# A change to a kernel

A Trainium2 kernel in raw Bass. Each change is traced through the code before it is run; then its result is given, and at the end why.

## The inputs

From the reference program:

~~~python
kernel_name = 'mk_decoder_preln_d2_seqx_r4_7573a1'
~~~

The reference program's inputs, by name, type and shape:

~~~text
x: float32 [32, 128, 256]
ctx_1024: float32 [32, 128, 256]
L0_attn_in_proj_w: float32 [512, 256]
L0_attn_in_proj_b: float32 [512]
L0_attn_conv_w: float32 [256, 1, 4]
L0_attn_conv_b: float32 [256]
L0_attn_bc_w: float32 [32, 256]
L0_attn_bc_b: float32 [32]
L0_attn_dt_w: float32 [256, 256]
L0_attn_dt_b: float32 [256]
L0_attn_A_log: float32 [256, 16]
L0_attn_D: float32 [256]
L0_attn_out_w: float32 [256, 256]
L0_attn_out_b: float32 [256]
L0_attn_ln_g: float32 [256]
L0_attn_ln_b: float32 [256]
L0_xattn_Wq: float32 [256, 256]
L0_xattn_Wk: float32 [256, 256]
L0_xattn_Wv: float32 [256, 256]
L0_ffn_norm1_w: float32 [256]
L0_ffn_norm2_w: float32 [256]
L0_ffn_wq: float32 [256, 256]
L0_ffn_wk: float32 [256, 256]
L0_ffn_wv: float32 [256, 256]
L0_ffn_wo: float32 [256, 256]
L0_ffn_router_w: float32 [256, 8]
L0_ffn_sh_gate: float32 [256, 512]
L0_ffn_sh_up: float32 [256, 512]
L0_ffn_sh_down: float32 [512, 256]
L0_ffn_e_gate: float32 [8, 256, 512]
L0_ffn_e_up: float32 [8, 256, 512]
L0_ffn_e_down: float32 [8, 512, 256]
L1_attn_Wi: float32 [256, 256]
L1_attn_bi: float32 [256]
L1_attn_Wh: float32 [256, 256]
L1_attn_bh: float32 [256]
L1_xattn_Wqkv: float32 [256, 768]
L1_xattn_bqkv: float32 [768]
L1_xattn_Wqkv_aux: float32 [256, 768]
L1_xattn_bqkv_aux: float32 [768]
L1_xattn_Wo: float32 [256, 256]
L1_xattn_bo: float32 [256]
L1_xattn_g: float32 [16]
L1_ffn_gate_w: float32 [8, 256]
L1_ffn_balance_bias: float32 [8]
L1_ffn_w1: float32 [8, 512, 256]
L1_ffn_w2: float32 [8, 256, 512]
~~~

## The kernel

This version passes the check below. Parts that the changes do not touch are left out, as marked.

~~~python
import numpy as np
import concourse.bass as bass
from concourse import mybir
from contextlib import ExitStack
F32 = mybir.dt.float32
BF16 = mybir.dt.bfloat16
U32 = mybir.dt.uint32
I32 = mybir.dt.int32
ALU = mybir.AluOpType
ACT = mybir.ActivationFunctionType
AX = mybir.AxisListType
def after(eng, sem, count):
    if not isinstance(count, int) or count > 0:
        eng.wait_ge(sem, count)
# ... lines 15 to 26 left out
    while any(h is not None for h in heads):
# ... lines 28 to 32 left out
        self.eng, self.sem, self.per, self.turn, self.k = eng, sem, per, turn, 0
# ... lines 34 to 43 left out
class Stage:
    def __init__(self, nc, numbers, side=None):
        self.nc, self.stack, self.numbers, self.left, self.side = nc, ExitStack(), numbers, list(numbers), side
    def take(self, name, shape, dtype=F32):
        return self.stack.enter_context(self.nc.sbuf_tensor(name, shape, dtype, side=self.side))
    def sem(self, name):
        return self.stack.enter_context(self.nc.semaphore(name, num=self.left.pop(0)))
    def gpsimd_sem(self, name):
        return self.stack.enter_context(self.nc.semaphore(name, num=self.left.pop()))
    def end(self):
        self.stack.close()
# ... lines 55 to 57 left out
D, L, KD, NS = 256, 128, 2, 16
GS = 4
GT = GS * L
# ... lines 61 to 71 left out
def list_plan(groups):
    early = early_units(groups)
# ... lines 74 to 87 left out
NH, DH = 16, 16
# ... lines 89 to 95 left out
def decoder_kernel(nc, ins, out):
    NG = ins["x"].shape[0] // GS
    ctx = ExitStack()
    def sem(name):
        return ctx.enter_context(nc.semaphore(name))
    def keep(name, shape, dtype=F32):
        return ctx.enter_context(nc.sbuf_tensor(name, shape, dtype))
# ... lines 103 to 107 left out
    x_first, x_rest = [sem("x_first0"), sem("x_first1")], sem("x_rest")
    setup, stored = sem("setup"), sem("stored")
    cleared, zeroed, listed = sem("cleared"), sem("zeroed"), sem("listed")
    UNITS = units_of_list(NG)
# ... lines 112 to 114 left out
    SLOTS = len(PLACE_PLAN)
    PLACES = sum(split_units(NG)) - split_units(NG)[1] // 2
    ROW = D + 2 * E
    rows_by_expert = nc.dram_tensor("rows_by_expert", (PLACES * UR, ROW), F32, kind="Internal").ap()
# ... lines 119 to 124 stand in the diff
    mamba_mem = Stage(nc, sem_set[0])
    BLANKS = (E * REGION + E * UR) // UR
# ... lines 127 to 284 left out
    def mamba_late_vector(dve, g, p):
        part = lambda t, c: t[:, c * GT:c * GT + GT]
# ... lines 287 to 417 left out
        last = isinstance(g, int) and g == NG - 1
# ... lines 419 to 552 left out
    def mamba(eng, early, late, scan, back, first=None):
# ... lines 554 to 569 left out
    def early_router(tag, mem, table, FB, SB, number, full, empty, x_in, plan):
        t = lambda name, shape, dtype=F32: mem.take(f"{tag}_{name}", shape, dtype)
        s = lambda name: mem.sem(f"{tag}_{name}")
        TOP = 2
# ... lines 574 to 581 left out
        top, part, weight = t("top", [128, TOP, GS]), t("part", [128, GS]), t("weight", [128, TOP, GS])
# ... lines 583 to 586 left out
        run = table["run"]
        counted, mean, scaled, normed, exped, link_s, chose, placed, chain_s, tabled, ready_places = map(s, (
            "counted", "mean", "scaled", "normed", "exped", "link", "chose", "placed", "chain", "tabled", "ready_places"))
# ... lines 590 to 817 left out
        return dict(v=v, setup_pool=setup_pool, constants_tensor=constants_tensor, constants_vector=constants_vector, rows=(rows_tensor, rows_vector, rows_scalar, rows_pool),
                    rank=(rank_tensor, rank_vector, rank_scalar, rank_pool), total_tensor=total_tensor,
                    early_table_vector=early_table_vector, late_table_vector=late_table_vector,
                    ready_places=ready_places, in_list=in_list, scatters=SCATTERS)
    MAPS = 8
    PLAN = {
        "b": dict(front=[2, 5, 8, 12, 15, 18, 28, 32], taken=[2, 4, 8, 14, 2, 18, 28, 38],
                  back=[22, 25], out_at=[22, 24], early=[14, 14, 24]),
# ... lines 826 to 832 stand in the diff
    ROUTE = dict(stats=14, scale=8, norm=18, turn=[25, 32, 32], taken=[26, 28], add=36,
                 exp=34, route=[36, 46, 46, 48], rank=50,
                 scatter=[50, 50, 54, 58, 58, 64, 68, 68])
    LAST = dict(back=[52, 0], out_at=[54, 2], total=54, early_table=58,
# ... lines 837 to 844 stand in the diff
        first_mem = Stage(nc, (), side="right") if begun else mem
        t = lambda name, shape, dtype=F32: mem.take(f"{tag}_{name}", shape, dtype)
        t0 = lambda name, shape, dtype=F32: first_mem.take(f"{tag}_{name}", shape, dtype)
        s = lambda name: mem.sem(f"{tag}_{name}")
# ... lines 849 to 873 left out
        if table:
            cT = dead[0][:, 2560:4608].rearrange("p (z k t) -> p z k t", z=2, k=KD)
# ... lines 876 to 883 stand in the diff
        FB = PS[:, 7]
        SB = PS[:, 5]
        router = early_router("f", mem, table, FB, SB, lambda *x: fb_number[x], full, empty, back_in, ROUTE) if table else None
        inner = ahead() if ahead else None
        hn = t0("hn", [128, GS, D]) if rms else None
        if table:
# ... lines 890 to 892 left out
            kT0 = dead[1][:, 3072:7168].rearrange("p (k s a e t) -> p k s a e t", k=KD, s=GS, a=A, e=2)
            q0 = dead[1][:, 7168:8192].rearrange("p (k t) -> p k t", k=KD)
# ... lines 895 to 910 stand in the diff
        TR = PS[:, 4:6].rearrange("p b (h q) -> p (b h) q", h=4)
        CT = PS[:, 6, 0:2 * L]
        RT = PS[:, 6, 2 * L:4 * L]
        def front_bank(g, j):
# ... lines 915 to 925 stand in the diff
        front_parts = [("tr", 0), ("tr", 1)]
        for c in range(KD):
            front_parts += [("q", c)] + [("k", a, c) for a in range(A)]
        front_parts += [("v", a, h) for a in range(A) for h in range(2)]
        back_parts = [("o", 0), ("o", 1)] if out_w else [("xb", 0), ("xb", 1)]
        NF, NB = len(front_parts), len(back_parts)
        STEPS = 10 * PAIRS
        plan = PLAN[tag]
        front_at, front_taken, back_at, out_at = (plan[n] for n in ("front", "taken", "back", "out_at"))
# ... lines 935 to 948 left out
        def product(kind, g, j):
            if table:
                return fb_number[kind, g, j]
            if kind == "front":
                if isinstance(g, int) and g < 2:
                    return g * NF + j
                return 2 * NF + (g - 2) * (NF + NB) + in_turn.index((kind, j))
            if isinstance(g, int) and g >= NG - 2:
                return 2 * NF + (NG - 2) * (NF + NB) + (g - NG + 2) * NB + j
            return 2 * NF + g * (NF + NB) + in_turn.index((kind, j))
# ... lines 959 to 972 left out
        def setup_vector(dve):
            dve.wait_ge(loaded, 16 * n_loads)
            nc.vector.tensor_reduce(parity[:], v["mask"].rearrange("p (r e) -> p e r", e=2), AX.X, ALU.add).then_inc(parity_set, 1)
            if biased:
                dve.wait_ge(parity_set, 1)
# ... lines 978 to 980 left out
                dve.wait_ge(recip, 2)
# ... lines 982 to 987 left out
                for a in range(A):
                    for c in range(KD):
                        wv = heads(halves[f"wv{a}"][:, c])
                        nc.vector.tensor_tensor(wv, wv, share[:, a].unsqueeze(2).broadcast_to([128, NH, DH]), ALU.mult).then_inc(ready, 1)
                for a in range(A):
                    nc.vector.tensor_tensor(bv_mix[:, a], v[f"bv{a}"][:], share_f[:, a], ALU.mult).then_inc(ready, 1)
                dve.wait_ge(ready, READY_V + A)
                nc.vector.tensor_tensor(bv_mix[:, 0], bv_mix[:, 0], bv_mix[:, 1], ALU.add).then_inc(ready, 1)
                dve.wait_ge(ready, READY_V + A + 1)
# ... lines 997 to 1004 stand in the diff
            nc.gpsimd.memset(va[0][:], 0.0).then_inc(ones_set, 1)
            nc.gpsimd.memset(va[1][:], 0.0).then_inc(ones_set, 1)
        def constants_vector(dve):
# ... lines 1008 to 1011 left out
            if biased:
                dve.wait_ge(x_done, 1)
                nc.vector.tensor_tensor(v["bo"][:], v["bo"][:], SB[:, 0:D], ALU.add).then_inc(ready, 1)
                dve.wait_ge(ready, READY_WIDE + 1)
        def constants_tensor(pe):
            if table:
                router["constants_tensor"](pe)
            if biased:
# ... lines 1020 to 1022 left out
                step.then_inc(x_done, 1)
        def setup_scalar(act):
            act.wait_ge(loaded, 16 * n_loads)
            nc.scalar.activation(share[:, 1], v["gate"][:], ACT.Tanh, scale=0.5).then_inc(recip, 1)
            nc.scalar.activation(share_f[:, 1], v["gate_f"][:], ACT.Tanh, scale=0.5).then_inc(recip, 1)
        recip0 = 2 if biased else 0
# ... lines 1029 to 1071 left out
        def early_scalar(act, g, p, at=norm_at):
# ... lines 1073 to 1086 left out
        def front_scalar(act, g, p, at=front_taken):
            for j, part in enumerate(front_parts):
                yield at[j]
                n = product("front", g, j)
                bank = front_bank(g, j)
# ... lines 1092 to 1115 left out
                step.then_inc(empty, 1)
        def front_tensor(pe, g, p, at=front_at):
            for j, part in enumerate(front_parts):
                yield at[j]
                n = product("front", g, j)
                bank = front_bank(g, j)
                if is_first(g) and not begun:
# ... lines 1123 to 1128 stand in the diff
                    for k in range(GS):
                        step = nc.tensor.transpose(bank[:, k * L:k * L + L], (hn[:, k] if rms else xn[:, p, k])[:, c * 128:c * 128 + 128],
# ... lines 1131 to 1162 left out
        def map_of(i, r, x, e):
            _, c, j = unit(i)
            return (x, MAPS * c + 4 * j + 2 * r + e) if A == 2 else (0, MAPS * x + 4 * j + 2 * r + e)
        def is_first(g):
# ... lines 1167 to 1180 stand in the diff
                        step = nc.tensor.matmul(PS[:, r, at:at + 2 * A * L], q[p][row:row + 32, c, k * L:k * L + L],
# ... lines 1182 to 1188 stand in the diff
                    step = nc.tensor.transpose(TR[:, m], pr[:, i % 2, m], ident[:])
                step.then_inc(turned, 1)
            def values(g, p, d):
# ... lines 1192 to 1199 stand in the diff
                            a, head = map_of(2 * d + r // 2, r % 2, x, e)
                            step = nc.tensor.matmul(CT[32 * r:32 * r + 32, x * L:x * L + L], va[p][:, a, k, head],
                                                    pT[:, r // 2, 4 * (r % 2) + 2 * x + e], start=e == 0, stop=e == 1,
# ... lines 1203 to 1218 stand in the diff
                transposes(g, 2 * d + 1)
                yield at + 2
# ... lines 1221 to 1223 left out
                if following:
                    transposes(following[0], 2 * following[2])
# ... lines 1226 to 1234 stand in the diff
                after(dve, halved, u - 1)
# ... lines 1236 to 1242 stand in the diff
                                        AX.X, ALU.add).then_inc(gathered, 1)
                dve.wait_ge(gathered, turn + 1)
                after(dve, spread, turn)
                nc.vector.reciprocal(den[:], den[:]).then_inc(inverted, 1)
                dve.wait_ge(inverted, turn + 1)
                for x in range(2):
                    step = nc.vector.tensor_copy(rec[:, x].rearrange("p (r e) d -> p r e d", e=2),
                                                 den[:].rearrange("p j (r x e) -> p (j r) x e", x=2, e=2)[:, :, x]
# ... lines 1251 to 1257 stand in the diff
                if d == 0:
                    after(dve, full, product("back", g - 2, 1) + 1 if not isinstance(g, int) or g > 1 else 0)
                if A == 2:
                    nc.vector.tensor_tensor(flat(part[:]), CT, rT[:], ALU.mult).then_inc(mixed, 1)
                    dve.wait_ge(mixed, turn + 1)
                    nc.vector.tensor_tensor(oT[:, p, c, k * L:k * L + L], part[:, 0], part[:, 1], ALU.add).then_inc(joined, 1)
# ... lines 1264 to 1275 stand in the diff
                invert(g, d)
                yield at + 4
                if following:
                    soften(following[0], following[1] + 1)
                yield at + 6
                mix(g, p, d)
# ... lines 1282 to 1306 stand in the diff
                    exps(*following)
                yield at + 4
# ... lines 1309 to 1312 left out
                if following:
                    exps(following[0], following[1] + 1)
# ... lines 1315 to 1333 stand in the diff
                yield at + 4
                if following:
                    sums(following[0], following[1] + 1)
                yield at + 8
        def back_tensor(pe, g, p, parts=range(NB), at=back_at):
            for j in parts:
                part = back_parts[j]
# ... lines 1341 to 1347 stand in the diff
                        if out_w:
                            step = nc.tensor.matmul(FB[:, k * D:k * D + D], oT[:, p, c, row:row + L], halves["wo"][:, c],
                                                    start=c == 0, stop=c == KD - 1)
                        else:
                            step = nc.tensor.transpose(FB[:, k * D + c * 128:k * D + c * 128 + 128], oT[:, p, c, row:row + L], ident[:])
                step.then_inc(full, 1)
        def back_vector(dve, g, p, parts=range(NB), at=out_at):
            for j in parts:
                    h = back_parts[j][1]
                    yield at[h]
                    turn = 2 * g + h
                    dve.wait_ge(full, product("back", g, j) + 1)
                    o = FB.rearrange("p (k d) -> p k d", k=2)
                    if not out_w:
                        nc.vector.tensor_tensor(X[:, g, 2 * h:2 * h + 2], X[:, g, 2 * h:2 * h + 2], o, ALU.add).then_inc(empty, 1)
                    elif rms:
                        after(dve, x1_scale, 2 * g)
                        after(dve, kept, 2 * g + 2)
                        nc.vector.tensor_tensor(x1[:, h], o, H[:, g, 2 * h:2 * h + 2], ALU.add).then_inc(empty, 1)
                        dve.wait_ge(empty, product("back", g, j) + 1)
                        nc.vector.tensor_tensor(X[:, g, 2 * h:2 * h + 2], X[:, g, 2 * h:2 * h + 2], x1[:, h], ALU.add).then_inc(back_in, 1)
                        for k in range(2):
                            step = nc.vector.bn_stats(st2[:, h, k], x1[:, h, k])
                        step.then_inc(x1_in, 1)
                        dve.wait_ge(x1_in, turn + 1)
                        nc.vector.tensor_copy(spare[:], eps[:, 0:1])
                        for k in range(2):
                            step = nc.vector.bn_aggr(mvs2[:, h, k], st2[:, h, k])
                        step.then_inc(x1_mean, 1)
                    else:
                        after(dve, back_in, turn)
                        nc.vector.tensor_tensor(o2[:], o, v["bo"][:].unsqueeze(1).broadcast_to([128, 2, D]), ALU.add).then_inc(empty, 1)
                        dve.wait_ge(empty, product("back", g, j) + 1)
                        nc.vector.tensor_tensor(X[:, g, 2 * h:2 * h + 2], X[:, g, 2 * h:2 * h + 2], o2[:], ALU.add).then_inc(back_in, 1)
# ... lines 1382 to 1398 left out
        def run(eng, early, front, units, back, n=None, first=nothing, second=nothing, third=nothing):
            def turn(g, p):
                sides = []
# ... lines 1402 to 1412 stand in the diff
                    sides.append(router["rows"][n](eng, g - 1, 1 - p))
                if table and g > 0:
# ... lines 1415 to 1427 left out
            if table:
                for g in range(NG):
                    turn(g, g % 2)
                eng.wait_ge(cleared, turn_of_list)
                late = LAST["route"]
                sides = [router["rows"][n](eng, NG - 1, 1, late), router["rank"][n](eng, NG - 1, 1, late)]
# ... lines 1434 to 1447 stand in the diff
            yield
        if begun:
            early, late = begun["early"]
            def begin_tensor(pe):
                yield begun["front"][0]
                pe.wait_ge(cleared, begun["cleared"])
                pe.wait_ge(begun["bank"][0], begun["bank"][1])
                yield from front_tensor(pe, 0, 0, begun["front"])
            def begin_vector(dve):
                yield begun["setup"]
                dve.wait_ge(cleared, begun["cleared"])
                setup_vector(dve)
                yield from early_vector(dve, 0, 0, early[0])
            def begin_scalar(act):
# ... lines 1462 to 1468 stand in the diff
                pool.wait_ge(cleared, begun["cleared"])
                yield from early_pool(pool, 0, 0, early[1])
            begin_early = [lambda pe: none(pe, 0, 0), begin_vector, begin_scalar, begin_pool]
            begin_last = [begin_tensor, lambda dve: early_vector(dve, 1, 1, late[0]),
                          lambda act: merged(front_scalar(act, 0, 0, begun["taken"]), early_scalar(act, 1, 1, late[2])),
                          lambda pool: early_pool(pool, 1, 1, late[1])]
        if table:
            out_late = LAST["out_at"]
            last_sides = [lambda pe, p: [back_tensor(pe, NG - 1, p, [0], LAST["back"]), router["total_tensor"](pe, 0, LAST["total"])],
                          lambda dve, p: [back_vector(dve, NG - 1, p, [0], out_late), router["early_table_vector"](dve, LAST["early_table"])],
                          lambda act, p: [], lambda pool, p: []]
            end_sides = [lambda pe: [back_tensor(pe, NG - 1, 1, [1], LAST["back"]), router["total_tensor"](pe, 1, LAST["late_total"])],
                         lambda dve: [back_vector(dve, NG - 1, 1, [1], out_late), router["late_table_vector"](dve, LAST["late_table"])],
                         lambda act: [], lambda pool: []]
            turn_of_list = turn + 4
            places = list_experts("f", mem, 0, table, result, dead, router, lambda sp: store_x(sp, NG - 1),
                                  ended=dict(mixed=(mixed, PAIRS * NG), drawn=(drawn, PAIRS * NG), shifted=(shifted, UNITS * NG),
                                             taken=(taken, UNITS * NG), valued=(valued, PAIRS * (NG - 1))))
# ... lines 1487 to 1491 left out
        def sync(sp):
# ... lines 1493 to 1497 left out
            if cT is not None:
                if table:
# ... lines 1500 to 1503 left out
                    sp.wait_ge(cleared, turn_of_list)
                    places["sync"](sp)
                    return
                with sp.Fori(0, (NG - 2) // 2) as pair:
                    load_ctx(sp, 2 * pair + 2, 0)
# ... lines 1509 to 1515 stand in the diff
            if not ahead and not begun:
                warm(nc, SB, ident, 4)
            if ahead:
                inner["add_tensor"](pe, 0, h_turned, h_added)
# ... lines 1520 to 1532 stand in the diff
                    inner["add_vector"](dve, g, h_turned, h_added)
            def rest():
                add(2, NG)
                if not ahead and not begun:
                    setup_vector(dve)
# ... lines 1538 to 1554 stand in the diff
        t = lambda name, shape: mem.take(f"{tag}_{name}", shape)
        s = lambda name: mem.sem(f"{tag}_{name}")
# ... lines 1557 to 1559 left out
        vec, mean, chain, scaled_by, normed, turned, taken, kept = map(s, (
# ... lines 1561 to 1563 left out
        def vector(dve):
            def take(g, p):
                dve.wait_ge(turned, g + 1)
                for c in range(KD):
                    if scale is None:
                        step = nc.vector.tensor_copy(dst_g[:, c, g], TB(p)[:, c])
                    else:
                        step = nc.vector.tensor_tensor(dst_g[:, c, g], TB(p)[:, c], scale[:, c:c + 1].broadcast_to([128, GT]), ALU.mult)
                step.then_inc(taken, 1)
# ... lines 1573 to 1654 left out
        return dict(vector=vector, pool=pool, scalar=scalar, tensor=tensor, kept=kept)
    def recurrence(tag, turn, following):
# ... lines 1657 to 1677 left out
        in_T, taken = ([s(f"{n}{c}") for c in range(KD)] for n in ("in_T", "taken"))
# ... lines 1679 to 1684 left out
        def bank(at, m):
# ... lines 1686 to 1722 left out
        def front_scalar(act):
            def take(g):
                act.wait_ge(in_T[1], g + 1)
                nc.scalar.activation(xT_g[:, 1, g], TB(g, 1).rearrange("p (b t) -> p b t", b=GS), ACT.Copy).then_inc(taken[1], 1)
# ... lines 1727 to 1745 left out
        def tensor(pe):
# ... lines 1747 to 1754 left out
            def step(at):
                for m in range(KD):
                    for k in range(KD):
                        if m == 0:
                            pe.wait_ge(tanhed[k], at + 1)
                        product = nc.tensor.matmul(bank(at, m), wh_k[:, k, m * 128:m * 128 + 128],
# ... lines 1761 to 1815 left out
        return dict(sync=sync, tensor=tensor, scalar=scalar, vector=vector, pool=pool, add_tensor=add_tensor, add_vector=add_vector)
    def experts(tag, turn, src, src_wide, rows_by_expert, out_by_token, listed):
        E = 8
        SHN = NG - 2
        OUT = 4
        UNITS, GIVEN = SLOTS, units_of_list(NG)
# ... lines 1822 to 1882 left out
        logit, logit_in, back, routed, exped, link_s, chose, ranked, placed = map(s, (
            "logit", "logit_in", "back", "routed", "exped", "link", "chose", "ranked", "placed"))
        full, silued, hidden, down, taken, turned, turned_in = map(s, (
            "full", "silued", "hidden", "down", "taken", "turned", "turned_in"))
# ... lines 1887 to 2083 left out
        def unit_tensor(pe, u, kind, at, p, r, q, before, ahead, again=None, steps=range(4)):
# ... lines 2085 to 2106 left out
        def unit_scalar(act, u, kind, at, p, r, q, before, ahead, again=None, steps=range(4)):
# ... lines 2108 to 2113 left out
        def unit_vector(dve, u, kind, at, p, r, q, before, ahead, again=None, steps=range(4)):
# ... lines 2115 to 2139 left out
        def run(eng, unit, output, first_rows, middle, later):
            SHR = lambda g, gp, r=0: ("shared", g, gp, r, 0)
            LST = lambda j, q, kind="list": (kind, j, q % 2, ring_of(q % 2), q)
            unit(eng, 0, *SHR(0, 0), None, "shared", steps=range(2))
            middle(eng)
            unit(eng, 0, *SHR(0, 0), None, "shared", steps=range(2, FC))
            later(eng)
            with eng.Fori(0, SHN // 2 - 1) as pair:
                unit(eng, 2 * pair + 1, *SHR(2 * pair + 1, 1), SHR(2 * pair, 0), "shared")
                unit(eng, 2 * pair + 2, *SHR(2 * pair + 2, 0), SHR(2 * pair + 1, 1), "shared")
            unit(eng, SHN - 1, *SHR(SHN - 1, 1), SHR(SHN - 2, 0), None)
            first_rows(eng, 0, 0, "list")
            unit(eng, SHN, *LST(0, 0), SHR(SHN - 1, 1), "list")
            with eng.Fori(0, SINGLE) as turn:
                j = 4 * turn + 1
                unit(eng, j + SHN, *LST(j, 1), LST(j - 1, 0), "list")
                unit(eng, j + (SHN + 1), *LST(j + 1, 2), LST(j, 1), "half")
                unit(eng, j + (SHN + 2), *LST(j + 2, 3, "half"), LST(j + 1, 2), "list")
                unit(eng, j + (SHN + 3), *LST(j + 3, 0), LST(j + 2, 3, "half"), "list")
            for j in range(4 * SINGLE + 1, UNITS):
                unit(eng, SHN + j, *LST(j, j % OUT), LST(j - 1, (j - 1) % OUT), "list" if j + 1 < UNITS else None)
            last = LST(UNITS - 1, (UNITS - 1) % OUT)
            for g in range(SHN, NG):
                now = SHR(g, (UNITS + g) % 2, AGAIN)
                unit(eng, UNITS + g, *now, last, None, again=g - SHN)
                last = now
            output(eng, UNITS + NG - 1, *last)
# ... lines 2167 to 2256 left out
        return dict(sync=sync, tensor=tensor, scalar=scalar, vector=vector, pool=pool)
    def list_experts(tag, mem, turn, table, result, dead, router, store_rest, ended):
        FC, UT = 4, UR // 128
        UPS, WN = KD * 512, KD * 512 + 4 * D
        RING, OUT = 3, 4
# ... lines 2262 to 2276 left out
        turned, turned_in, up, hidden, down, mixed, weighed, sent_to = map(s, (
# ... lines 2278 to 2366 left out
        def vector(dve):
            yield 0
            for u in range(SLOTS):
# ... lines 2370 to 2382 left out
                for k in range(n):
                    dve.wait_ge(down, upto[u] + k + 1)
                    nc.vector.tensor_scalar(y[:, u % OUT, k], DB(k), share[:, k:k + 1], None, ALU.mult).then_inc(mixed, 1)
                yield 10 * u + 14
        def pool(pl):
            yield 8
            for u in range(SLOTS):
                pl.wait_ge(mixed, upto[u + 1])
# ... lines 2391 to 2401 left out
        return dict(sync=sync, tensor=tensor, scalar=scalar, vector=vector, pool=pool)
    h_mem = Stage(nc, ())
    H_wide = h_mem.take("H", [128, NG, GS, ROW])
# ... lines 2405 to 2414 stand in the diff
    f_mem = Stage(nc, ())
    f = lambda name, shape, dtype=F32: f_mem.take(f"f_{name}", shape, dtype)
    const = f("const", [128, 128 + E + REGION // UR + UNITS])
    table = dict(in_list=in_place, const=const, before_me=const[:, 0:128], order=const[:, 128:128 + E], whole=const[:, 128 + E:128 + E + REGION // UR],
                 unit_no=f("unit_no", [128, SLOTS])[:], names=f("names", [128, E]), first_row=f("first_row", [128, E]),
                 run=f("run", [128, E]),
# ... lines 2421 to 2431 left out
    def pass_stage(eng, n):
        eng.drain().then_inc(passed[n], 1)
        eng.wait_ge(passed[n], 5)
        after(eng, cleared, n)
        eng.drain()
    block = ctx.enter_context(nc.Block())
    @block.sync
    def _(sp):
# ... lines 2440 to 2452 left out
        for n, st in enumerate(stages):
            sp.sem_inc(passed[n], 1)
            sp.wait_ge(passed[n], 5)
            after(sp, cleared, n)
            sp.drain()
# ... lines 2458 to 2465 left out
    def _(pool):
# ... lines 2467 to 2469 left out
        nc.gpsimd.memset(neg_half[:], -0.5).then_inc(setup, 1)
        mamba_setup_pool(pool)
# ... lines 2472 to 2480 stand in the diff
            st["pool"](pool)
    @block.scalar
    def _(act):
        mamba_setup_scalar(act)
# ... lines 2485 to 2491 stand in the diff
        dve.sem_inc(m_z, 1)
# ... lines 2493 to 2506 stand in the diff
    import ml_dtypes
    import concourse.bacc as bacc
# ... lines 2509 to 2564 left out
    shared = np.concatenate([rows_in(f[n]) for n in ("sh_gate", "sh_up", "sh_down")], 1)
# ... lines 2566 to 2582 left out
~~~

## The check

Each version is built for the chip and then run in the instruction-level simulator with its race detector on. The run must end, and the outputs must be finite and agree with the reference within bounds. A version can fail by a data race, a semaphore race, a deadlock, NaN or inf, wrong values, a read of memory that it has not written, or a refusal by the build. The simulator fills memory that was never written with NaN and refuses most reads of bytes that still belong to an earlier tile.

## Change 1, to the kernel above

~~~diff
--- before.py
+++ after.py
@@ -119,6 +119,8 @@
     out_by_token = nc.dram_tensor("out_by_token", (NG * GT, D), F32, kind="Internal").ap()
     rows_in_place = nc.dram_tensor("rows_in_place", (E * REGION + E * UR, ROW), F32, kind="Internal").ap()
     emptied, blank_set, in_place = sem("emptied"), sem("blank_set"), [sem("in_place0"), sem("in_place1")]
+    unit_sems = {name: sem(f"u_{name}") for name in ("scored", "maxed", "shifted", "exped", "halved", "summed", "gathered", "inverted",
+                                                     "recip", "spread", "drawn", "turned", "taken", "valued", "mixed")}
     passed = [sem(f"passed{n}") for n in range(STAGES)]
     own = passed[-1].num + 1
     sem_set = [range(own, own + SET), range(own + SET, own + 2 * SET)]
@@ -826,7 +828,7 @@
         "c": dict(front=[0, 5, 8, 12, 18, 20, 22, 30], taken=[2, 4, 8, 14, 18, 4, 24, 28],
                   back=[25, 32], out_at=[26, 36], early=[6, 18, 24]),
         "begin_c": dict(setup=4, early=[[6, 18, 24], [6, 18, 24]], front=[5, 8, 12, 15, 18, 22, 28, 32], taken=[6, 8, 14, 16, 18, 22, 28, 34],
-                        back=[0, 2], out_at=[2, 4]),
+                        back=[0, 2], out_at=[2, 4], last_back=[0, 2], last_out=[2, 4]),
         "e": dict(front=[2, 12, 18, 18, 22, 42, 48, 52, 55, 60, 62, 70], taken=[2, 14, 6, 18, 22, 42, 46, 52, 54, 58, 64, 74],
                   back=[0, 8], out_at=[2, 8], early=[16, 30, 48]),
     }
@@ -837,8 +839,8 @@
                 route=dict(stats=4, scale=5, norm=16, turn=[24, 28, 34], taken=[26, 30], add=36,
                            exp=40, route=[42, 44, 46, 52], rank=52, scatter=[56, 60, 64, 68, 72, 76, 80, 84]),
                 late_total=58, late_table=62)
-    def attention(tag, turn, sets, relu=False, rms=None, out_w=None, table=None, result=None, ahead=None, begun=None, then=None):
-        A = len(sets)
+    def attention(tag, turn, sets, relu=False, rms=None, out_w=None, table=None, result=None, ahead=None, begun=None, then=None, shared=None, base=0):
+        A, turn_of = len(sets), turn
         UNITS = GS * A * KD
         PAIRS = UNITS // 2
         mem = Stage(nc, sem_set[turn])
@@ -876,8 +878,8 @@
             va0 = dead[0][:, 4608:8704].rearrange("p (a s h d) -> p a s h d", a=A, s=GS, h=NH)
         else:
             cT = t("cT", [128, 2, KD, GT]) if "ctx" in sets else None
-            va0 = t0("va0", [128, A, GS, NH, 2 * DH])
-        va = [va0, t("va1", [128, A, GS, NH, 2 * DH])]
+            va0 = None if shared else t("va0", [128, A, GS, NH, 2 * DH])
+        va = shared["va"] if shared else [va0, t("va1", [128, A, GS, NH, 2 * DH])]
         st, mvs, rs = t0("st", [128, GS, 6]), t0("mvs", [128, GS, 2]), t0("rs", [128, 8, GS])
         spare, spare2 = t0("spare", [128, 1]), t0("spare2", [128, 1])
         full, empty, back_in = s("full"), s("empty"), s("back_in")
@@ -895,16 +897,19 @@
         else:
             xn = None if rms else t("xn", [128, 2, GS, D])
             xT = t0("xT", [128, KD, GT])
-            kT0, q0 = t0("kT0", [128, KD, GS, A, 2, L]), t0("q0", [128, KD, GT])
-        kT, q = [kT0, t("kT1", [128, KD, GS, A, 2, L])], [q0, t("q1", [128, KD, GT])]
-        pr = t("pr", [128, 2, 8, L])
-        pT = t("pT", [128, 2, 8, L])
-        mx = t("mx", [128, 2, 8])
-        hs, qs = t("hs", [128, 2, MAPS, L // 2]), t("qs", [128, 2, MAPS, L // 4])
-        den, rec = t("den", [128, 2, MAPS]), t("rec", [128, 2, MAPS, DH])
-        rT = t("rT", [128, 2 * L])
-        part = t("part", [128, 2, L]) if A == 2 else None
-        oT = t("oT", [128, 2, KD, GT])
+            kT0, q0 = (None, None) if shared else (t("kT0", [128, KD, GS, A, 2, L]), t("q0", [128, KD, GT]))
+        kT, q = (shared["kT"], shared["q"]) if shared else ([kT0, t("kT1", [128, KD, GS, A, 2, L])], [q0, t("q1", [128, KD, GT])])
+        if shared:
+            pr, pT, mx, hs, qs, den, rec, rT, oT = (shared[n] for n in ("pr", "pT", "mx", "hs", "qs", "den", "rec", "rT", "oT"))
+            part = None
+        else:
+            pr, pT = t("pr", [128, 2, 8, L]), t("pT", [128, 2, 8, L])
+            mx = t("mx", [128, 2, 8])
+            hs, qs = t("hs", [128, 2, MAPS, L // 2]), t("qs", [128, 2, MAPS, L // 4])
+            den, rec = t("den", [128, 2, MAPS]), t("rec", [128, 2, MAPS, DH])
+            rT = t("rT", [128, 2 * L])
+            part = t("part", [128, 2, L]) if A == 2 else None
+            oT = t("oT", [128, 2, KD, GT])
         x1 = t("x1", [128, 2, 2, D]) if rms else None
         st2, mvs2, rs2 = t("st2", [128, 2, 2, 6]), t("mvs2", [128, 2, 2, 2]), t("rs2", [128, 2, 2])
         scores_of = lambda i: PS[:, 2 * (i % 2):2 * (i % 2) + 2].rearrange("p b (h k) -> p (b h) k", h=4)
@@ -915,11 +920,11 @@
             return PS[:, (7, 0, 1, 2)[j % 4]] if is_first(g) and not begun else FB
         loaded, ready, ctx_in, ones_set = s("loaded"), s("ready"), [s("ctx_in0"), s("ctx_in1")], s("ones_set")
         mean, scaled_by, normed, vec, pool_c = s("mean"), s("scaled_by"), s("normed"), s("vec"), s("pool_c")
-        parity_set, halved, summed, gathered, spread, drawn = map(s, (
-            "parity_set", "halved", "summed", "gathered", "spread", "drawn"))
-        kept, inverted = s("kept"), s("inverted")
-        scored, shifted, maxed, exped, turned, taken, valued, mixed, recip, joined, x_done = map(s, (
-            "scored", "shifted", "maxed", "exped", "turned", "taken", "valued", "mixed", "recip", "joined", "x_done"))
+        parity_set, kept, joined, x_done = map(s, ("parity_set", "kept", "joined", "x_done"))
+        of_units = ("scored", "maxed", "shifted", "exped", "halved", "summed", "gathered", "inverted", "recip", "spread", "drawn",
+                    "turned", "taken", "valued", "mixed")
+        scored, maxed, shifted, exped, halved, summed, gathered, inverted, recip, spread, drawn, turned, taken, valued, mixed = (
+            shared[n] if shared else s(n) for n in of_units)
         x1_in, x1_mean, x1_scale = s("x1_in"), s("x1_mean"), s("x1_scale")
         h_turned, h_added = (s("h_turned"), s("h_added")) if ahead else (None, None)
         n_loads = len(wide) + len(vecs) + (len(router["v"]) if table else 0)
@@ -997,8 +1002,8 @@
                 for c in range(KD):
                     nc.vector.tensor_copy(bv_wide[:, c], bv_mix[:, 0, c:c + 1].broadcast_to([128, 128])).then_inc(ready, 1)
             else:
-                nc.vector.memset(va[0][:], 0.0).then_inc(ones_set, 1)
                 if not begun:
+                    nc.vector.memset(va[0][:], 0.0).then_inc(ones_set, 1)
                     nc.vector.memset(va[1][:], 0.0).then_inc(ones_set, 1)
         def setup_pool(pool):
             router["setup_pool"](pool)
@@ -1123,6 +1128,8 @@
                     after(pe, empty, max(n - 3, min(n, 2)))
                 else:
                     after(pe, empty, n)
+                if begun and isinstance(g, int) and g == 1 and j == 0:
+                    pe.wait_ge(begun["bank"][0], begun["bank"][2])
                 if part[0] == "tr":
                     c = part[1]
                     after(pe, normed, g + 1)
@@ -1167,14 +1174,18 @@
             return isinstance(g, int) and g == 0
         def is_last(g):
             return isinstance(g, int) and g == NG - 1
+        def is_next(g):
+            return then is not None and isinstance(g, int) and g == NG
         def units_tensor(pe, g, p):
             def scores(g, p, d):
                 k, c_of, _ = unit(2 * d)
                 if is_first(g):
                     after(pe, empty, product("front", g, NF - 1) + 1)
+                elif is_next(g):
+                    pe.wait_ge(then["empty"], 2 + (1 + A) * KD)
                 elif d < A:
                     after(pe, empty, product("front", g, 1 + (1 + A) * (d + 1 if A == 2 else KD)) + 1)
-                after(pe, shifted, UNITS * g + 2 * d)
+                after(pe, shifted, UNITS * (g + base) + 2 * d)
                 for c in [c_of] if A == 2 else range(KD):
                     for r in range(4):
                         row, at = 32 * r, 0 if A == 2 else 2 * L * c
@@ -1182,7 +1193,7 @@
                                                 kT[p][row:row + 32, c, k].rearrange("p a e k -> p (a e k)"), start=True, stop=True)
                 step.then_inc(scored, 1)
             def transposes(g, i):
-                u = UNITS * g + i
+                u = UNITS * (g + base) + i
                 after(pe, exped, u + 1)
                 after(pe, taken, u)
                 for m in range(MAPS):
@@ -1192,8 +1203,8 @@
                 k = unit(2 * d)[0]
                 if d == 0:
                     after(pe, empty, product("front", g, NF - 1) + 1)
-                after(pe, taken, UNITS * g + 2 * d + 2)
-                after(pe, mixed, PAIRS * g + d)
+                after(pe, taken, UNITS * (g + base) + 2 * d + 2)
+                after(pe, mixed, PAIRS * (g + base) + d)
                 for x in range(2):
                     for e in range(2):
                         for r in range(4):
@@ -1203,16 +1214,16 @@
                                                     tile_position=(0, 32 * r))
                 step.then_inc(valued, 1)
             def spreads(g, d):
-                after(pe, recip, recip0 + PAIRS * g + d + 1)
+                after(pe, recip, recip0 + PAIRS * (g + base) + d + 1)
                 for x in range(2):
                     step = nc.tensor.transpose(RT[:, x * L:x * L + L], flat(rec[:, x]), ident[:])
                 step.then_inc(spread, 1)
-            if is_first(g):
+            if is_first(g) and not begun:
                 scores(g, p, 0)
                 transposes(g, 0)
             for d in range(PAIRS):
                 at = 10 * d
-                following = (g, p, d + 1) if d + 1 < PAIRS else None if is_last(g) else (g + 1, 1 - p, 0)
+                following = (g, p, d + 1) if d + 1 < PAIRS else None if is_last(g) and then is None else (g + 1, 1 - p, 0)
                 if following:
                     scores(*following)
                 yield at
@@ -1226,9 +1237,9 @@
                 yield at + 8
         def units_vector(dve, g, p):
             def soften(g, i):
-                u = UNITS * g + i
+                u = UNITS * (g + base) + i
                 if i % 2 == 0:
-                    dve.wait_ge(scored, PAIRS * g + i // 2 + 1)
+                    dve.wait_ge(scored, PAIRS * (g + base) + i // 2 + 1)
                 nc.vector.tensor_reduce(mx[:, i % 2], scores_of(i), AX.X, ALU.max).then_inc(maxed, 1)
                 dve.wait_ge(maxed, u + 1)
                 after(dve, turned, u - 1)
@@ -1236,7 +1247,7 @@
                 nc.vector.tensor_tensor(pr[:, i % 2], scores_of(i), mx[:, i % 2].unsqueeze(2).broadcast_to([128, MAPS, L]),
                                         ALU.subtract).then_inc(shifted, 1)
             def invert(g, d):
-                turn = PAIRS * g + d
+                turn = PAIRS * (g + base) + d
                 dve.wait_ge(summed, 2 * turn + 2)
                 after(dve, recip, recip0 + turn)
                 nc.vector.tensor_reduce(den[:].rearrange("p j m -> p (j m)"), qs[:].rearrange("p j m k -> p (j m) k"),
@@ -1251,7 +1262,7 @@
                                                  .unsqueeze(3).broadcast_to([128, 4, 2, DH]))
                 step.then_inc(recip, 1)
             def mix(g, p, d):
-                turn = PAIRS * g + d
+                turn = PAIRS * (g + base) + d
                 k, c, _ = unit(2 * d)
                 dve.wait_ge(valued, turn + 1)
                 dve.wait_ge(drawn, turn + 1)
@@ -1264,12 +1275,12 @@
                 else:
                     by_chunk = lambda b: b.rearrange("p (c q) -> p c q", c=KD)
                     nc.vector.tensor_tensor(oT[:, p, :, k * L:k * L + L], by_chunk(CT), by_chunk(rT[:]), ALU.mult).then_inc(mixed, 1)
-            if is_first(g):
+            if is_first(g) and not begun:
                 soften(g, 0)
                 soften(g, 1)
             for d in range(PAIRS):
                 at = 10 * d
-                following = (g, 2 * d + 2) if d + 1 < PAIRS else None if is_last(g) else (g + 1, 0)
+                following = (g, 2 * d + 2) if d + 1 < PAIRS else None if is_last(g) and then is None else (g + 1, 0)
                 if following:
                     soften(*following)
                 yield at + 2
@@ -1282,25 +1293,25 @@
                 yield at + 8
         def units_scalar(act, g, p):
             def take(g, i):
-                u = UNITS * g + i
+                u = UNITS * (g + base) + i
                 after(act, turned, u + 1)
-                after(act, valued, PAIRS * g + i // 2)
+                after(act, valued, PAIRS * (g + base) + i // 2)
                 nc.scalar.activation(pT[:, i % 2].rearrange("p h q -> p (h q)"), flat(PS[:, 4:6]), ACT.Copy).then_inc(taken, 1)
             def exps(g, i):
-                act.wait_ge(shifted, UNITS * g + i + 1)
+                act.wait_ge(shifted, UNITS * (g + base) + i + 1)
                 nc.scalar.activation(pr[:, i % 2], pr[:, i % 2], ACT.Exp).then_inc(exped, 1)
             def draw(g, d):
-                turn = PAIRS * g + d
+                turn = PAIRS * (g + base) + d
                 act.wait_ge(spread, turn + 1)
                 after(act, mixed, turn)
                 nc.scalar.activation(rT[:], RT, ACT.Copy).then_inc(drawn, 1)
-            if is_first(g):
+            if is_first(g) and not begun:
                 exps(g, 0)
                 take(g, 0)
                 exps(g, 1)
             for d in range(PAIRS):
                 at = 10 * d
-                following = (g, 2 * d + 2) if d + 1 < PAIRS else None if is_last(g) else (g + 1, 0)
+                following = (g, 2 * d + 2) if d + 1 < PAIRS else None if is_last(g) and then is None else (g + 1, 0)
                 take(g, 2 * d + 1)
                 yield at + 2
                 if following:
@@ -1315,19 +1326,19 @@
                 yield at + 8
         def units_pool(pool, g, p):
             def sums(g, i):
-                turn = PAIRS * g + i // 2
-                pool.wait_ge(exped, UNITS * g + i + 1)
-                after(pool, summed, UNITS * g + i - 1)
+                turn = PAIRS * (g + base) + i // 2
+                pool.wait_ge(exped, UNITS * (g + base) + i + 1)
+                after(pool, summed, UNITS * (g + base) + i - 1)
                 nc.gpsimd.tensor_tensor(hs[:, i % 2], pr[:, i % 2, :, 0:L // 2], pr[:, i % 2, :, L // 2:L], ALU.add).then_inc(halved, 1)
-                pool.wait_ge(halved, UNITS * g + i + 1)
+                pool.wait_ge(halved, UNITS * (g + base) + i + 1)
                 after(pool, gathered, turn)
                 nc.gpsimd.tensor_tensor(qs[:, i % 2], hs[:, i % 2, :, 0:L // 4], hs[:, i % 2, :, L // 4:L // 2], ALU.add).then_inc(summed, 1)
-            if is_first(g):
+            if is_first(g) and not begun:
                 sums(g, 0)
                 sums(g, 1)
             for d in range(PAIRS):
                 at = 10 * d
-                following = (g, 2 * d + 2) if d + 1 < PAIRS else None if is_last(g) else (g + 1, 0)
+                following = (g, 2 * d + 2) if d + 1 < PAIRS else None if is_last(g) and then is None else (g + 1, 0)
                 yield at
                 if following:
                     sums(*following)
@@ -1341,7 +1352,7 @@
                 yield at[j]
                 n = product("back", g, j)
                 after(pe, empty, n)
-                after(pe, joined if A == 2 else mixed, PAIRS * g + PAIRS // 2 * (part[1] + 1))
+                after(pe, joined if A == 2 else mixed, PAIRS * (g + base) + PAIRS // 2 * (part[1] + 1))
                 for k in range(2):
                     row = (2 * part[1] + k) * L
                     for c in range(KD):
@@ -1402,11 +1413,13 @@
                 if then is not None and is_last(g):
                     if back is not none:
                         sides.append(back(eng, g - 1, 1 - p, range(NB), then["back"] if n == 0 else then["out_at"]))
-                    sides.append(then["last"][n](eng))
+                    sides.append(then["last_turn"][n](eng))
                 elif not isinstance(g, int) or g > 0:
                     sides.append(back(eng, g - 1, 1 - p))
                 if then is not None and isinstance(g, int) and g == NG - 2:
-                    sides.append(then["early"][n](eng))
+                    sides.append(then["first_turn"][n](eng))
+                if begun and is_first(g):
+                    sides.append(begun["last_back"][n](eng))
                 if not isinstance(g, int) or g + 1 < NG:
                     sides.append(front(eng, g + 1, 1 - p))
                 if table and g > 0:
@@ -1434,14 +1447,20 @@
                 weave(listed_places[n](eng), merged(*end_sides[n](eng), *sides))
                 return
             turn(0, 0)
+            if begun:
+                eng.drain().then_inc(passed[begun["passed"]], 1)
             with eng.Fori(0, (NG - 4) // 2) as pair:
                 turn(2 * pair + 1, 1)
                 turn(2 * pair + 2, 0)
             turn(NG - 3, 1)
             turn(NG - 2, 0)
             turn(NG - 1, 1)
-            if then is not None and n == 0:
-                eng.wait_ge(then["empty"], then["taken"])
+            if then is not None:
+                return
+            if begun and n == 3:
+                eng.wait_ge(passed[begun["passed"]], 5)
+                eng.sem_clear(sem_set[1 - turn_of])
+                eng.drain().then_inc(cleared, 1)
             alone(back(eng, NG - 1, 1))
         def none(eng, g, p):
             return
@@ -1462,7 +1481,6 @@
                 yield early[2]
                 act.wait_ge(cleared, begun["cleared"])
                 act.wait_ge(parity_set, 1)
-                act.wait_ge(ones_set, 1)
                 yield from early_scalar(act, 0, 0, early[2])
             def begin_pool(pool):
                 yield early[1]
@@ -1509,7 +1527,8 @@
                     load_ctx(sp, 2 * pair + 3, 1)
         def tensor(pe):
             def consts_taken():
-                pe.wait_ge(ones_set, 2)
+                if not begun:
+                    pe.wait_ge(ones_set, 2)
                 if biased:
                     pe.wait_ge(ready, READY_WIDE + 1)
             constants_tensor(pe)
@@ -1520,13 +1539,10 @@
                 inner["add_tensor"](pe, 1, h_turned, h_added)
             run(pe, none, front_tensor, units_tensor, back_tensor, 0, third=consts_taken)
         def scalar(act):
-            def taken_over():
-                if begun:
-                    act.wait_ge(ones_set, 2)
             def after_setup():
                 act.wait_ge(parity_set, 1)
-                act.wait_ge(ones_set, 2 if not begun else 1)
-            run(act, early_scalar, front_scalar, units_scalar, none, 2, second=after_setup, third=taken_over)
+                act.wait_ge(ones_set, 2)
+            run(act, early_scalar, front_scalar, units_scalar, none, 2, second=after_setup)
         def vector(dve):
             def add(lo, hi):
                 for g in range(lo, hi if ahead else lo):
@@ -1538,17 +1554,22 @@
                 constants_vector(dve)
             run(dve, early_vector, none, units_vector, back_vector, 1, first=lambda: add(0, 1), second=lambda: add(1, 2), third=rest)
         def pool(pl):
-            if begun:
-                nc.gpsimd.memset(va[1][:], 0.0).then_inc(ones_set, 1)
             run(pl, early_pool, none, units_pool, back_pool if rms else none, 3)
         if begun:
             def begin_sync(sp):
                 sp.wait_ge(cleared, begun["cleared"])
                 setup_load(sp)
-            begins = dict(sync=begin_sync, early=begin_early, last=begin_last, empty=empty, taken=NF)
+            begins = dict(sync=begin_sync, first_turn=begin_early, last_turn=begin_last, empty=empty, taken=NF)
             first_mem.end()
         mem.end()
-        return dict(begins=begins if begun else None, bank=(empty, 0 if table else product("back", NG - 2, NB - 1) + 1),
+        def last_back_tensor(pe):
+            yield then["last_back"][0]
+            pe.wait_ge(then["empty"], then["taken"])
+            yield from back_tensor(pe, NG - 1, 1, range(NB), then["last_back"])
+        last_back = [last_back_tensor, lambda dve: back_vector(dve, NG - 1, 1, range(NB), then["last_out"]),
+                     lambda act: none(act, 0, 0), lambda pool: none(pool, 0, 0)]
+        return dict(begins=begins if begun else None, last_back=last_back,
+                    bank=(empty, 0, 0) if table else (empty, product("back", NG - 2, NB - 1) + 1, product("back", NG - 1, NB - 1) + 1),
                     x_done=x_done, back_in=back_in, sync=sync, tensor=tensor, scalar=scalar, vector=vector, pool=pool, inner=inner,
                     early=dict(sync=lambda sp: (setup_load(sp), first_ctx(sp)), vector=setup_vector, scalar=setup_scalar, pool=setup_pool))
     def feature_rows(tag, mem, src, dst, then, norm=False, scale=None, xn=None, keep_rows=None):
@@ -2405,10 +2426,20 @@
     H = H_wide[:, :, :, 0:D]
     z_mem = Stage(nc, ())
     zeros = z_mem.take("zeros", [128, UR // 128, ROW])
-    after_b = dict(back=PLAN["begin_c"]["back"], out_at=PLAN["begin_c"]["out_at"])
-    b_attn = attention("b", 1, ["ctx"], relu=True, then=after_b)
-    c_attn = attention("c", 0, ["x"], rms=True, out_w=True, begun=dict(PLAN["begin_c"], cleared=1, bank=b_attn["bank"]))
+    u_mem = Stage(nc, ())
+    u = lambda name, shape: u_mem.take(f"u_{name}", shape)
+    of_units = {"kT": [u(f"kT{p}", [128, KD, GS, 1, 2, L]) for p in range(2)], "q": [u(f"q{p}", [128, KD, GT]) for p in range(2)],
+                "va": [u(f"va{p}", [128, 1, GS, NH, 2 * DH]) for p in range(2)], "pr": u("pr", [128, 2, 8, L]), "pT": u("pT", [128, 2, 8, L]),
+                "mx": u("mx", [128, 2, 8]), "hs": u("hs", [128, 2, 8, L // 2]), "qs": u("qs", [128, 2, 8, L // 4]), "den": u("den", [128, 2, 8]),
+                "rec": u("rec", [128, 2, 8, DH]), "rT": u("rT", [128, 2 * L]), "oT": u("oT", [128, 2, KD, GT])}
+    of_units |= unit_sems
+    begin_c = PLAN["begin_c"]
+    after_b = dict(begin_c)
+    b_attn = attention("b", 1, ["ctx"], relu=True, then=after_b, shared=of_units)
+    c_attn = attention("c", 0, ["x"], rms=True, out_w=True, shared=of_units, base=NG, begun=dict(
+        begin_c, cleared=1, passed=1, bank=b_attn["bank"], last_back=b_attn["last_back"], early=begin_c["early"]))
     after_b |= c_attn["begins"]
+    u_mem.end()
     z_mem.end()
     experts0 = experts("d", 1, H, H_wide, rows_by_expert, out_by_token, listed)
     h_mem.end()
@@ -2472,9 +2503,10 @@
         pool.wait_ge(setup, 17)
         mamba(pool, mamba_early_pool, mamba_late_pool, mamba_scan_pool, mamba_back_pool)
         for n, st in enumerate(stages):
-            pass_stage(pool, n)
-            pool.sem_clear(sem_set[n % 2])
-            pool.drain().then_inc(cleared, 1)
+            if n != 1:
+                pass_stage(pool, n)
+                pool.sem_clear(sem_set[n % 2])
+                pool.drain().then_inc(cleared, 1)
             if n == 0:
                 nc.gpsimd.memset(zeros[:, :, 0:D + E], 0.0).then_inc(zeroed, 1)
                 nc.gpsimd.memset(zeros[:, :, D + E:ROW], float(2 * NG * GT)).then_inc(zeroed, 1)
@@ -2485,7 +2517,8 @@
         act.wait_ge(m_padded, 1)
         mamba(act, mamba_early_scalar, mamba_late_scalar, mamba_scan_scalar, mamba_back_scalar, mamba_first_scalar)
         for n, st in enumerate(stages):
-            pass_stage(act, n)
+            if n != 1:
+                pass_stage(act, n)
             st["scalar"](act)
     @block.vector
     def _(dve):
@@ -2493,14 +2526,16 @@
         dve.wait_ge(setup, 17)
         mamba(dve, mamba_early_vector, mamba_late_vector, mamba_scan_vector, mamba_back_vector, mamba_setup_vector)
         for n, st in enumerate(stages):
-            pass_stage(dve, n)
+            if n != 1:
+                pass_stage(dve, n)
             st["vector"](dve)
     @block.tensor
     def _(pe):
         pe.wait_ge(setup, 17)
         mamba(pe, mamba_early_tensor, mamba_late_tensor, mamba_scan_tensor, mamba_back_tensor, mamba_first_tensor)
         for n, st in enumerate(stages):
-            pass_stage(pe, n)
+            if n != 1:
+                pass_stage(pe, n)
             st["tensor"](pe)
     ctx.close()
 def kernel(**inputs):
~~~

### Trace

1. Hunks in order.
 - Fifteen kernel-wide semaphores `u_*`.
 - `begin_c` gains `last_back=[0, 2]`, `last_out=[2, 4]`.
 - `attention` gains `shared` and `base`; `va`, `kT`, `q`, `pr`, `pT`, `mx`, `hs`, `qs`, `den`, `rec`, `rT`, `oT` come from `shared`.
 - The unit semaphores come from `shared`.
 - The memset of `va[0]` moves under `if not begun`.
 - `front_tensor` gains a wait on `begun["bank"][2]` for g = 1, j = 0, on bank `FB` (PSUM 7).
 - `is_next`; unit counts use `g + base`; the unit pipeline crosses from b to c.
 - `run`: renamed `first_turn`/`last_turn`, new side `last_back` in turn 0 of c, a drain that increments `passed[1]`, an early return for b, a clear of set 1 by Pool late in c.
 - `ones_set` waits removed for c; Pool memset of `va[1]` removed.
 - `bank` becomes a triple; `last_back` generators are added.
 - `u_mem` is allocated; b and c are built with it.
 - `pass_stage` is skipped for n = 1 on four engines.

2. Sizes. `UNITS = 4 * 1 * 2 = 8`, `PAIRS = 4`, and the front of b or c has 2 + 2*2 + 2 = 8 parts, with NB = 2. `u_mem` takes, per partition, kT 16384, q 8192, va 16384, pr and pT 16384, hs 4096, qs 2048, mx and den 128, rec and rT 2048, oT 8192: 73856 bytes. These replace the separate copies in b and the right-hand copies that c held beside b, so the growth is negative. The semaphore total depends on `SET` and `STAGES`, which are left out.

3. Shared counts. Is c's first unit numbered after b's last? b at g = 15 covers u = 120..127; its successor (16, 0, 0) gives `UNITS * (16 + 0) = 128`. c at g = 0 with `base=NG` also gives 128. `scored` is awaited at 4*16 + 0 + 1 = 65 by both. `recip0` is 0 without a bias. The seam agrees.

4. Prologue at the seam. c skips `scores(g, p, 0)`, `soften`, `exps`, `take` and `sums` because of `if is_first(g) and not begun`. In b's last turn, d = 3 makes `following` equal (16, 0, 0), so the skipped parts run there. `scores` waits for `then["empty"]` at 2 + 2*2 = 6. c's first six front parts are issued at 5, 8, 12, 15, 18, 22 and taken at 6..22, all before the scores ahead of step 30. That wait is met.

5. Are the shared `kT[0]`, `q[0]`, `va[0]` overwritten too early by c's front 0 in b's turn 15? They were last read for b's g = 14 by scores and values issued in turn 14 or earlier. The Trainium skill's TensorE page has matmuls complete in program order, and c's products are issued later on that queue. The Scalar copies follow those products. The zero half of `va` was written by b's memsets, waited for through `ones_set` by b. This closes.

6. The deferred back of b. b now returns after `turn(NG - 1, 1)`, so parts 0 and 1 of back(15) are not issued in b. They are issued only by `last_back_tensor` in c's `turn(0, 0)`:
 `yield then["last_back"][0]`, `pe.wait_ge(then["empty"], then["taken"])`, `yield from back_tensor(pe, NG - 1, 1, range(NB), then["last_back"])`.
 `after_b |= c_attn["begins"]` fills `then` before anything runs. `taken` is NF = 8; c's front 0 is all issued at 5..32 in b's last turn, so this wait is met. The yields are 0, 0, 2: part 0 belongs to step 0 and part 1 to step 2.

7. The new front wait. In the same turn, `sides.append(front(eng, g + 1, 1 - p))` gives `front_tensor(pe, 1, 1)` with its default `at=front_at`. That is `plan["front"]` for tag "c", printed as `front=[0, 5, 8, 12, 18, 20, 22, 30]`. For j = 0 it yields 0, then executes `after(pe, empty, 8)`, met by c's front 0, then
 `if begun and isinstance(g, int) and g == 1 and j == 0: pe.wait_ge(begun["bank"][0], begun["bank"][2])`.
 The semaphore is b's `empty`; the third entry is `product("back", NG - 1, NB - 1) + 1`. For b this is 2*8 + 14*10 + 1*2 + 1 + 1 = 160.

8. Who supplies the increments 159 and 160? b's fronts give 16*8 = 128 and backs 0..14 give 15*2 = 30, which make 158. The last two come from `back_vector(dve, NG - 1, 1, range(NB), then["last_out"])`, whose line `nc.vector.tensor_tensor(X[...], X[...], o, ALU.add).then_inc(empty, 1)` runs once per part after `dve.wait_ge(full, product("back", g, j) + 1)`. The second needs `full` at 160 from part 1 of `back_tensor` on the PE.

9. Can part 1 be ahead of that wait in the PE's instruction stream? The PE is one stream and the generators are combined by step number. `merged` and `weave` bodies are mostly left out, but the numbering shows their rule: `product` places back parts by `in_turn`, and steady backs at 25, 32 are counted among fronts 0..30. The heads at the turn's start are 0 (last back) and 0 (front). Whichever way the tie is broken, the front's j = 0 work at 0 comes before the last back's work at 2. The stream is back part 0 (or the front first), the wait for b's `empty` >= 160, then back part 1.

10. Could another engine rescue it? With part 0 issued first, Vector raises `empty` to 159 at its step 2, then waits for `full` >= 160 at step 4. PE waits for 160 on `empty`. Scalar, Pool and SP never increment b's `empty` for a back part, because their `last_back` entries are `none` or absent. A tie broken the other way leaves the count at 158. Neither order reaches 160. b's first back wait, `after(pe, empty, n)` with n = 158, is met and does not alter this. The cycle is PE front(1) wait, PE back part 1 behind it, Vector's last add.

11. Is the wait perhaps met by stale counts? b's set 1 is cleared only by Pool at c's end, after `passed[1]` reaches 5, and PE's increment of `passed[1]` follows this turn. The count is therefore not cleared before this wait, and only b's own fronts and backs raise it. The bank entry used by c's front 0, 158, is met, which is why execution gets as far as the turn.

12. Remaining places. The clear of set 1 after five drains comes after all b waits, including the one for 160, since each engine drains after turn 0. SP adds its own `passed[1]`. `cleared` then reaches 2 for the next stage. `oT[1]`, read by the last back, is next written by c's g = 1 mix, in a later turn. No earlier fault is visible.

13. Weighing. Nothing printed shows a build refusal or a race before c's turn 0. The count that c's front(1) needs at step 0 includes a back part that the same engine issues at step 2. This stall occurs on every schedule, whatever the timing. The forecast is a hang at the start of c, with PE and Vector waiting on each other.

Verdict before the run: it deadlocks (chance of passing: 6 in 100).

### Result

The version deadlocked.

~~~text
DeadlockException: Deadlock detected!
simulate(): machine quiescent with 7 timeline(s) still parked — deadlock:
  Core 0: PE waits for DVE, DVE waits for PE.
  The program has branches, so an instruction said to be still to come may never run.
  Core 0: PE is stuck at I-23124 (EventSemaphore, just before kernel.py:1137): b_empty (Sem193) is 79 and must be >= 80. DVE I-15027 (TensorTensor, kernel.py:1373) would add 1, but DVE is stuck at it.
  Core 0: DVE is stuck at I-15027 (TensorTensor, kernel.py:1373): b_full (Sem192) is 79 and must be >= 80. PE I-23144 (Matmult, kernel.py:1363) would add 1, but comes 18 instructions after I-23124, where PE is stuck.
  Core 0: SP is stuck at I-154 (EventSemaphore): passed1 (Sem128) is 1 and must be >= 5. PL I-3306 (Drain, just after kernel.py:1335) would add 1, but comes 46 instructions after I-3232, where PL is stuck; 3 more instructions would add to it.
  Core 0: ACT is stuck at I-8246 (EventSemaphore, just before kernel.py:1299): u_turned (Sem123) is 65 and must be >= 66. PE I-23138 (Matmult, kernel.py:1200) would add 1, but comes 13 instructions after I-23124, where PE is stuck; 46 more instructions would add to it.
  Core 0: PL is stuck at I-3232 (EventSemaphore, just before kernel.py:1332): u_exped (Sem115) is 66 and must be >= 67. ACT I-8251 (Activation, kernel.py:1302) would add 1, but comes 3 instructions after I-8246, where ACT is stuck; 45 more instructions would add to it.
~~~

## Trying a fix

Steps 9 and 10 found this: PE's wait at I-23124 for `b_empty` 80 precedes I-23144, which gives DVE's I-15027 its `b_full` 80. With NG = 8, step 7's 160 becomes 80. Both 79s show part 0 winning the tie at 0; only part 1 is too late.

~~~diff
--- before.py
+++ after.py
@@ -829,5 +829,5 @@
                   back=[25, 32], out_at=[26, 36], early=[6, 18, 24]),
         "begin_c": dict(setup=4, early=[[6, 18, 24], [6, 18, 24]], front=[5, 8, 12, 15, 18, 22, 28, 32], taken=[6, 8, 14, 16, 18, 22, 28, 34],
-                        back=[0, 2], out_at=[2, 4], last_back=[0, 2], last_out=[2, 4]),
+                        back=[0, 2], out_at=[2, 4], last_back=[0, 0], last_out=[2, 4]),
         "e": dict(front=[2, 12, 18, 18, 22, 42, 48, 52, 55, 60, 62, 70], taken=[2, 14, 6, 18, 22, 42, 46, 52, 54, 58, 64, 74],
                   back=[0, 8], out_at=[2, 8], early=[16, 30, 48]),
~~~

Part 1 now ties with the front at 0. The side listed first likely wins, since `b_full` is 79. Part 1 waits for `b_empty` 79, which DVE supplied while PE was stuck; DVE then needs only `b_full` 80. No count or space changes. The risk is what follows: the left-out merge rule, the late clear of set 1, and memory of c over b's without a stage barrier between them. Chance of passing: 77 in 100.

The patched version passed the check.

The pass confirms that part 1 ahead of the g = 1 front removes the stall; the patched version was not run on a chip. That the side listed first wins a tie was inferred from the counts, since the merge code is left out. The patch cures the fault and keeps the whole change. For the check, no other place needs mending.

## Why change 1 failed

The deciding rule comes from the code and the message: a wait must not stand ahead, in one engine's stream, of the work that leads to its increment. Before the change, b's last back ran in `alone(back(eng, NG - 1, 1))` and this wait did not exist. A chip would hang too, since the Trainium skill's page on debugging hangs lists unsatisfiable semaphore waits as a cause.

The trace in hindsight. The verdict before the run was right. Steps 7 to 10 decided it.

Several numbers rest on an NG wrongly taken as 16; `NG = ins["x"].shape[0] // GS` with x of 32 and `GS = 4` gives 8, as does the message.
- Step 3: "b at g = 15 covers u = 120..127" should be g = 7, u = 56..63. The seam is at 64, and `scored` is awaited at 33.
- Steps 3 and 4: "(16, 0, 0)" is (8, 0, 0).
- Steps 5 and 6: turn 15 and back(15) are 7; "g = 14" is 6.
- Step 7: "+ 1 = 160" is 80.
- Step 8: "which make 158" is 64 + 14 = 78.
- Steps 8 to 12 give 158, 159 and 160 for 78, 79 and 80.

Step 12's "five drains" are four drains and SP's `sp.sem_inc(passed[n], 1)`; the total of 5 is right.

Step 9 rested on left-out merge code and left the tie open; the cycle itself is unaffected. The patched version does depend on the tie, and its pass agrees with the order read from the message.

To carry over. When deferred work shares an engine with work that waits for its completion, check in that engine's stream that every deferred part which the awaited count needs, directly or through another engine, comes before the wait.
